# A change to a kernel

A Trainium2 kernel in raw Bass. Each change is traced through the code before it is run; then its result is given, and at the end why.

## The inputs

From the reference program:

~~~python
kernel_name = 'mk_gnn_resnorm_d4_gnn_r64_f66bf6'
~~~

The reference program's inputs, by name, type and shape:

~~~text
x: float32 [100000, 64]
src: int32 [25000]
dst: int32 [25000]
edge_attr_3: float32 [25000, 3]
L0_gnn_Wd1: float32 [3, 64]
L0_gnn_bd1: float32 [64]
L0_gnn_g1: float32 [64]
L0_gnn_b1: float32 [64]
L0_gnn_Wd2: float32 [64, 64]
L0_gnn_bd2: float32 [64]
L0_gnn_g2: float32 [64]
L0_gnn_b2: float32 [64]
L0_gnn_W1: float32 [64, 64]
L0_gnn_W2: float32 [64, 64]
L0_gnn_W3: float32 [64, 64]
L1_gnn_W_l: float32 [64, 64]
L1_gnn_W_r: float32 [64, 64]
L1_gnn_b: float32 [64]
L1_gnn_gamma: float32 [64]
L1_gnn_beta: float32 [64]
L2_gnn_W: float32 [1, 128]
L2_gnn_b: float32 [1]
L3_gnn_W1: float32 [128, 64]
L3_gnn_b1: float32 [128]
L3_gnn_W2: float32 [128, 128]
L3_gnn_b2: float32 [128]
L3_gnn_W3: float32 [64, 128]
L3_gnn_b3: float32 [64]
~~~

## The kernel

This version passes the check below. Parts that the changes do not touch are left out, as marked.

~~~python
import math
import concourse.bass as bass
from concourse import mybir
from contextlib import ExitStack
F32 = mybir.dt.float32
I32 = mybir.dt.int32
BF16 = mybir.dt.bfloat16
F16 = mybir.dt.float16
ALU = mybir.AluOpType
ACT = mybir.ActivationFunctionType
AX = mybir.AxisListType.X
N = 100000
E = 25000
C = 64
H = 128
P = 128
CT = 4
CE = CT * P
ITERS = -(-E // (2 * CE))
EP = ITERS * 2 * CE
NT = EP // P
ST = 10
NODE_ROWS = 8
DN = P * NODE_ROWS
# ... lines 25 to 32 stand in the diff
NODE_PAIRS = D_FULL // 2 + 1
EPS = 1e-5
# ... lines 35 to 40 left out
    def sb(self, name, shape, dt=F32):
        return self.ctx.enter_context(self.nc.sbuf_tensor(name, shape, dt))
    def dram(self, name, shape, dt=F32):
        return self.nc.dram_tensor(name, shape, dt, kind="Internal").ap()
class Stage:
# ... lines 46 to 51 left out
    def sb(self, name, shape, dt=F32):
        return self.ctx.enter_context(self.nc.sbuf_tensor(f"{self.name}_{name}", shape, dt))
    def ps(self, name, shape, dt=F32):
        return self.ctx.enter_context(self.nc.psum_tensor(f"{self.name}_{name}", shape, dt))
    def sem(self, name):
        s = self.nc.alloc_semaphore(f"{self.name}_{name}")
        self.sems.append(s)
        return s
# ... lines 60 to 67 left out
def groups(ap, n):
    return ap.rearrange("p (n f) -> p n f", n=n)
def over(ap, f):
    return ap.unsqueeze(2).to_broadcast([ap.shape[0], ap.shape[1], f])
def row(ap, n):
    return ap.rearrange("(a n) -> a n", a=1)
def build(nc, a, out):
    ctx = ExitStack()
    with ctx:
# ... lines 77 to 80 left out
        k.last = k.sb("last", [P, NT])
# ... lines 82 to 86 left out
        k.dinv = k.sb("dinv", [P, NT])
# ... lines 88 to 134 left out
        update_stage(nc, k)
        with nc.sbuf_tensor("rows", [P, NT * C], F32) as k.rows, nc.sbuf_tensor("dot", [P, NT], F32) as k.dot:
# ... lines 137 to 144 stand in the diff
    v = ap[bass.ds(i, 1)]
    return v.rearrange("a p t f -> (a p) t f")
def index_stage(nc, k, a):
    Q = NT // 2
    with Stage(nc, "ix") as g:
        ends = g.sb("ends", [Q, 6, 2 * P], I32)
        endf = g.sb("endf", [Q, 6, 2 * P])
        told, fore, jump = (g.sb(n, [Q, 2 * P]) for n in ("told", "fore", "jump"))
        marked = g.sem("marked"); wanted_out = g.sem("wanted_out")
        count, cumf, unit, zero_q, root = (g.sb(n, [Q, 2 * P]) for n in ("count", "cumf", "unit", "zero_q", "root"))
        rest = g.sb("rest", [Q, 2 * P])
# ... lines 156 to 162 left out
        dsteps = g.sem("dsteps"); dturned = g.sem("dturned"); dlogs = g.sem("dlogs"); roots_out = g.sem("roots_out")
# ... lines 164 to 170 left out
        dstp = a["dstp"]
# ... lines 172 to 175 left out
                def load(dst, src):
                    sp.dma_start(dst, src).then_inc(loaded, 16)
                    n_loads.append(1)
# ... lines 179 to 368 left out
def reuse(eng, sem, value):
    if not (isinstance(value, int) and value == 0):
        eng.wait_ge(sem, value)
def last_of(j, b):
    return 2 * j + (b + 1)
# ... lines 374 to 707 left out
        self.nc, self.k, self.x, self.first, self.count = nc, k, x, first, count
        F = NODE_ROWS * C
# ... lines 710 to 713 left out
        self.st = [g.sb(f"nst{b}", [P, 3, NODE_ROWS]) for b in range(2)]
# ... lines 715 to 732 left out
    def sp_store(self, sp, i):
        for b in range(2):
            p = self.parts(i, b)
            sp.wait_ge(self.d["norm"], last_of(i, b))
            sp.dma_start(groups(node_rows(self.k.x1, 2 * i + (2 * self.first + b), p), NODE_ROWS // 2), self.twos(b, p))\
                .then_inc(self.x1_out[b], 16)
# ... lines 739 to 744 left out
    def stored(self, sp):
        rest = 1 if self.first + self.count == NODE_PAIRS else 0
        for b in range(2):
            sp.wait_ge(self.x1_out[b], 16 * self.count)
            sp.wait_ge(self.turned_out[b], 16 * (self.count - b * rest))
# ... lines 750 to 821 left out
def attention_stage(nc, k, a):
    with Stage(nc, "at") as g:
        pairs = lambda name, shape, dt=F32: [g.sb(f"{name}{b}", shape, dt) for b in range(2)]
# ... lines 825 to 837 left out
        Q = pairs("Q", [P, 2 * CT * C])
# ... lines 839 to 842 left out
        st = pairs("st", [P, 3, 2 * CT])
# ... lines 844 to 850 left out
        lane = NodeLane(nc, g, k, a["x"], 0, ITERS)
# ... lines 852 to 1147 left out
def ring_count(q, w, per):
    return per // 2 * q + (per // 2 if w else per)
def by_ring(eng, step):
    assert ITERS % 2 == 1
    for q in range(3):
        step(q, q % 2)
    with eng.Fori(0, ITERS // 2 - 1) as j:
        step(2 * j + 3, 1)
        step(2 * j + 4, 0)
# ... lines 1157 to 1163 left out
def again(q):
    return not isinstance(q, int) or q >= 2
# ... lines 1166 to 1177 left out
    def step(q, w, more=True):
# ... lines 1179 to 1199 left out
class DenseLane:
    def __init__(self, nc, g, k, n):
        G, F = NODE_ROWS, NODE_ROWS * C
        self.nc, self.k = nc, k
        sb = lambda name, shape: g.sb(f"{name}{n}", shape)
# ... lines 1205 to 1211 left out
        self.st = sb("st", [P, 8, G])
# ... lines 1213 to 1217 left out
        self.o_out = g.sem(f"o_out{n}")
# ... lines 1219 to 1222 left out
    def sp_load(self, sp, i, w, c):
        if not isinstance(i, int) or i >= 2:
            sp.wait_ge(self.e["mixed2"], i - 1)
        sp.dma_start(self.X[w][:, :], dense_rows(self.k.x1, c)).then_inc(self.x_in[w], 16)
        if not isinstance(c, int) or c < D_FULL:
            sp.dma_start(self.XF[w][:, :], one_block(self.k.x1T, c)).then_inc(self.xf_in[w], 16)
    def sp_store(self, sp, i, c, out):
        sp.wait_ge(self.e["norm4"], i + 1)
        sp.dma_start(dense_rows(out, c), self.O[:, :]).then_inc(self.o_out, 16)
# ... lines 1232 to 1243 left out
    def pe_product(self, pe, i, w, c):
# ... lines 1245 to 1252 left out
    def act_relu(self, act, i):
        e = self.e
        act.wait_ge(e["product"], i + 1)
        reuse(act, e["upright"], i)
        self.nc.scalar.activation(self.U[:, :], self.pY[:, :], ACT.Relu, bias=self.k.col[:, 7:8]).then_inc(e["relu"], 1)
    def act_square(self, act, i):
        e = self.e
        act.wait_ge(e["relu"], i + 1)
        reuse(act, e["sums"], i)
        self.nc.scalar.activation(self.Q[:, :], self.U[:, :], ACT.Square).then_inc(e["sq"], 1)
    def pe_sums(self, pe, i):
# ... lines 1264 to 1269 left out
    def dve_clamp(self, dve, i):
# ... lines 1271 to 1275 left out
    def pe_upright(self, pe, i):
# ... lines 1277 to 1282 left out
    def act_log(self, act, i):
        e, st, s = self.e, self.st, self.nc.scalar
        act.wait_ge(e["clamped"], i + 1)
        reuse(act, e["scaled"], i)
        s.activation(st[:, 1, :], st[:, 0, :], ACT.Ln, scale=2.0 ** 20).then_inc(e["ln"], 1)
    def act_inverse(self, act, i):
        e, st, s = self.e, self.st, self.nc.scalar
        act.wait_ge(e["ln"], i + 1)
        s.activation(st[:, 1, :], st[:, 1, :], ACT.Exp, scale=-0.5, bias=self.k.eps[:, 2:3]).then_inc(e["inv"], 1)
    def dve_scale(self, dve, i):
# ... lines 1293 to 1297 left out
    def dve_mix2(self, dve, i, w):
        e = self.e
        dve.wait_ge(e["scaled"], i + 1)
        reuse(dve, e["sq2"], i)
        self.nc.vector.tensor_tensor(self.Y[:, :], self.T[:, :], self.X[w][:, :], ALU.add).then_inc(e["mixed2"], 1)
    def act_square2(self, act, i):
        e = self.e
        act.wait_ge(e["mixed2"], i + 1)
        reuse(act, e["sumsq2"], i)
        self.nc.scalar.activation(self.R[:, :], self.Y[:, :], ACT.Square).then_inc(e["sq2"], 1)
    def dve_sumsq2(self, dve, i):
# ... lines 1309 to 1313 left out
    def act_log2(self, act, i):
        e, st, s = self.e, self.st, self.nc.scalar
# ... lines 1316 to 1319 left out
    def act_dev2(self, act, i):
        e, st, s = self.e, self.st, self.nc.scalar
        act.wait_ge(e["ln2"], i + 1)
        s.activation(st[:, 3, :], st[:, 3, :], ACT.Exp, scale=-0.5).then_inc(e["dev2"], 1)
    def dve_norm2(self, dve, i, w):
# ... lines 1325 to 1330 left out
    def pe_turn3(self, pe, i, w):
# ... lines 1332 to 1337 left out
    def act_flat3(self, act, i):
        e = self.e
        act.wait_ge(e["turned3"], i + 1)
        reuse(act, e["first"], i)
        self.nc.scalar.activation(self.UF[:, :], self.pH[:, 0, :], ACT.Copy).then_inc(e["flat3"], 1)
    def pe_first(self, pe, i):
# ... lines 1344 to 1348 left out
    def act_hidden(self, act, i):
# ... lines 1350 to 1354 left out
    def pe_second(self, pe, i):
        pe.wait_ge(self.e["hid"], i + 1)
        for h in range(2):
            s = self.nc.tensor.matmul(self.pH[:, h, :], self.k.w2[:, :], self.H1[:, h, :], start=True, stop=True)
        s.then_inc(self.e["second"], 1)
    def act_deeper(self, act, i):
# ... lines 1361 to 1365 left out
    def pe_third(self, pe, i):
# ... lines 1367 to 1372 left out
    def act_zflat(self, act, i):
# ... lines 1374 to 1378 left out
    def pe_zback(self, pe, i):
# ... lines 1380 to 1384 left out
    def dve_max(self, dve, i):
# ... lines 1386 to 1390 left out
    def dve_less(self, dve, i):
# ... lines 1392 to 1396 left out
    def act_exp(self, act, i):
        e = self.e
        act.wait_ge(e["less"], i + 1)
        self.nc.scalar.activation(self.E[:, :], self.E[:, :], ACT.Exp).then_inc(e["exp"], 1)
    def dve_esum(self, dve, i):
        e, v = self.e, self.nc.vector
        dve.wait_ge(e["exp"], i + 1)
        v.tensor_reduce(out=self.st[:, 5, :], in_=groups(self.E[:, :], NODE_ROWS), op=ALU.add, axis=AX)\
            .then_inc(e["esum"], 1)
    def dve_recip(self, dve, i):
        e, v = self.e, self.nc.vector
        dve.wait_ge(e["esum"], i + 1)
        v.reciprocal(self.st[:, 5, :], self.st[:, 5, :]).then_inc(e["erec"], 1)
    def dve_soft(self, dve, i):
        e, G = self.e, NODE_ROWS
        dve.wait_ge(e["erec"], i + 1)
        self.nc.vector.tensor_tensor(groups(self.E[:, :], G), groups(self.E[:, :], G), over(self.st[:, 5, :], C),
                                     ALU.mult).then_inc(e["soft"], 1)
    def dve_mix4(self, dve, i, w):
        e = self.e
        dve.wait_ge(e["soft"], i + 1)
        self.nc.vector.scalar_tensor_tensor(self.E[:, :], self.E[:, :], -1.0 / C, self.X3[w][:, :], ALU.add, ALU.add)\
            .then_inc(e["mixed4"], 1)
    def act_square4(self, act, i):
        e = self.e
        act.wait_ge(e["mixed4"], i + 1)
        reuse(act, e["sumsq4"], i)
        self.nc.scalar.activation(self.Q4[:, :], self.E[:, :], ACT.Square).then_inc(e["sq4"], 1)
    def dve_sumsq4(self, dve, i):
# ... lines 1426 to 1430 left out
    def act_log4(self, act, i):
        e, st, s = self.e, self.st, self.nc.scalar
        act.wait_ge(e["sumsq4"], i + 1)
        reuse(act, e["norm4"], i)
        s.activation(st[:, 7, :], st[:, 6, :], ACT.Ln, scale=1.0 / C, bias=self.k.eps[:, 0:1]).then_inc(e["ln4"], 1)
    def act_dev4(self, act, i):
        e, st, s = self.e, self.st, self.nc.scalar
        act.wait_ge(e["ln4"], i + 1)
        s.activation(st[:, 7, :], st[:, 7, :], ACT.Exp, scale=-0.5).then_inc(e["dev4"], 1)
    def dve_norm4(self, dve, i):
# ... lines 1441 to 1445 left out
class LaneOrder:
    def __init__(self, lane, first, count):
        self.lane, self.first, self.count = lane, first, count
    def of(self, q):
        return tuple(q - d if 0 <= q - d < self.count else None for d in range(3))
    def run(self, eng, step):
        last = self.count - 2 + self.count % 2
# ... lines 1453 to 1459 left out
    def run_queue(self, sp, step):
# ... lines 1461 to 1468 left out
    def load(self, sp, i, w):
        if not isinstance(i, int) or i < self.count:
            self.lane.sp_load(sp, i, w, i + self.first)
    def store(self, sp, i, out):
        if not isinstance(i, int) or 0 <= i < self.count:
# ... lines 1474 to 1479 stand in the diff
        for b in range(2):
            pool.wait_ge(sems["copied"][b], 16 * j)
            gp.tensor_copy(idx[b][:, :], k.pos[:, bass.ds((2 * j + b) * CT, CT)]).then_inc(sems["staged"], 1)
        for b in range(2):
            pool.wait_ge(sems["staged"], last_of(j, b))
            pool.wait_ge(sems["landed"][b], 16 * j + 16)
# ... lines 1486 to 1492 left out
def mean_stage(nc, k, a):
    with Stage(nc, "me") as g:
        pairs = lambda name, shape, dt=F32: [g.sb(f"{name}{b}", shape, dt) for b in range(2)]
        both = lambda name, shape, dt=F32: [pairs(f"{name}{w}", shape, dt) for w in range(2)]
        W = both("W", [P, CT * C])
        X = both("X", [P, CE])
# ... lines 1499 to 1506 left out
        count = NODE_PAIRS - first
        lane = NodeLane(nc, g, k, a["x"], first, count)
# ... lines 1509 to 1522 left out
        def beside(q):
# ... lines 1524 to 1717 left out
def update_stage(nc, k):
    Q2 = NT // 2
    G = 2 * CT
    with Stage(nc, "up") as g:
        pairs = lambda name, shape, dt=F32: [g.sb(f"{name}{b}", shape, dt) for b in range(2)]
        both = lambda name, shape, dt=F32: [pairs(f"{name}{w}", shape, dt) for w in range(2)]
        X = both("X", [P, CE])
# ... lines 1725 to 1727 left out
        Q = pairs("Q", [P, G * C])
# ... lines 1729 to 1733 left out
        st = pairs("st", [P, 5, G])
# ... lines 1735 to 1916 left out
                    v.tensor_tensor(Y[b][:, CT * C:], T[b][:, CT * C:], R[w][b][:, :], ALU.add).then_inc(e["mixed"], 1)
# ... lines 1918 to 1991 left out
def attention2_stage(nc, k):
    Q2 = NT // 2
    G = 2 * CT
    with Stage(nc, "a2") as g:
# ... lines 1996 to 2004 left out
        st = g.sb("st", [P, 2, G])
        more, ahead, behind, cumf, cumb, pre_f, pre_b, zero, lg, mf, mb, top, ex, sf, sb_, al = (
# ... lines 2007 to 2020 left out
        with nc.Block() as block:
            @block.sync
            def _(sp):
                def load(q, w, used=True):
                    if used:
                        sp.wait_ge(e["back"], q - 1)
                    sp.dma_start(groups(D[w][:, :], G), one(by_pair(k.d2), q)).then_inc(own_in[w], 16)
                def store(q, w):
                    sp.wait_ge(e["norm"], q + 1)
                    sp.dma_start(one(by_pair(k.x3), q), groups(X3[w][:, :], G)).then_inc(x3_out[w], 16)
                    sp.wait_ge(e["over"], q + 1)
                    sp.dma_start(one(by_pair(k.d3), q), groups(D3[w][:, :], G)).then_inc(d3_out[w], 16)
# ... lines 2033 to 2090 left out
                def step(q, r, w):
                    if q is not None:
                        turn(q, w)
                        back(q, w)
# ... lines 2095 to 2115 left out
            def _(dve):
# ... lines 2117 to 2199 left out
                def total(q, b):
# ... lines 2201 to 2205 left out
                def step(q, r, w):
# ... lines 2207 to 2215 left out
                    if r is not None:
# ... lines 2217 to 2219 left out
                        v.tensor_tensor(groups(X3[1 - w][:, :], G), groups(pB[1 - w][:, :], G), over(st[:, 1, :], C),
                                        ALU.mult).then_inc(e["norm"], 1)
                    if q is not None:
                        total(q, 1)
                    if r is not None:
                        dve.wait_ge(e["norm"], r + 1)
                        if not isinstance(r, int) or r >= 2:
                            dve.wait_ge(d3_out[1 - w], ring_uses(r, 1 - w, 16) - 16)
                        v.tensor_tensor(groups(D3[1 - w][:, :], G), groups(X3[1 - w][:, :], G),
                                        over(k.dinv[:, bass.ds(r * G, G)], C), ALU.mult).then_inc(e["over"], 1)
                by_step(dve, step)
def gcn1_stage(nc, k, out):
    with Stage(nc, "g1") as g:
        pairs = lambda name, shape, dt=F32: [g.sb(f"{name}{b}", shape, dt) for b in range(2)]
# ... lines 2234 to 2237 left out
        HS = pairs("HS", [P, CT * H])
        HD = pairs("HD", [P, CT * H])
# ... lines 2240 to 2246 stand in the diff
        e = {n: g.sem(n) for n in ("starts", "turned", "flat", "product_s", "summed", "product_d", "relu_s", "done_d")}
        with nc.Block() as block:
# ... lines 2249 to 2254 left out
            def _(sp):
# ... lines 2256 to 2267 left out
                def store(q):
# ... lines 2269 to 2393 left out
            def _(dve):
# ... lines 2395 to 2413 left out
                def step(q, w, x, y, z):
# ... lines 2415 to 2435 left out
                    if x is not None:
                        lane.dve_sumsq2(dve, x)
                    if z is not None:
                        lane.dve_norm4(dve, z)
                    done(q, 1)
# ... lines 2441 to 2447 stand in the diff
        W = both("W", [P, CT * H])
        D = both("D", [P, CT * H])
# ... lines 2450 to 2453 left out
        HS = pairs("HS", [P, CE])
        HD = pairs("HD", [P, CE])
# ... lines 2456 to 2463 stand in the diff
        e = {n: g.sem(n) for n in ("starts", "turned_s", "turned_d", "flat_s", "summed", "joined",
                                   "product_s", "product_d", "relu_s", "relu_d", "third_s", "third_d", "z_s", "z_d")}
        with nc.Block() as block:
# ... lines 2467 to 2472 left out
            def _(sp):
                def own_rows(q, w, used=True):
                    for b in range(2):
# ... lines 2476 to 2481 left out
                        sp.dma_start(rr[w][b][:, :], k.roots[:, bass.ds(i * CE, CE)]).then_inc(own_in[w][b], 16)
                def store(q):
# ... lines 2484 to 2488 left out
                            .then_inc(zd_out[b], 16)
                def step(q, w):
# ... lines 2491 to 2504 stand in the diff
            @block.tensor
            def _(pe):
                t = nc.tensor
                b2 = k.parts[:, H:2 * H]
                def turn_d(q, w, b):
                    pe.wait_ge(own_in[w][b], ring_count(q, w, 32))
# ... lines 2511 to 2514 left out
                def turn_s(q, w, b):
                    pe.wait_ge(got[w][b], ring_count(q, w, 16 * CT))
# ... lines 2517 to 2527 left out
                def third(q, b, h, pt, ready, done):
                    pe.wait_ge(e[ready], last_of(q, b))
                    for n in range(CT):
# ... lines 2531 to 2566 stand in the diff
                s.preload_act_table_set(LN_EXP)
# ... lines 2568 to 2578 left out
                def copy_s(q, b):
# ... lines 2580 to 2624 stand in the diff
                v.memset(S[1][:, :], 0.0).then_inc(e["starts"], 1)
                dve.wait_ge(e["starts"], 1)
                def scan(q, b):
                    at = bass.ds((2 * q + b) * CE, CE)
# ... lines 2629 to 2640 left out
                def scale(q, b):
                    dve.wait_ge(e["third_d"], last_of(q, b))
                    reuse(dve, zd_out[b], 16 * q)
# ... lines 2644 to 2679 stand in the diff
        W = both("W", [P, CE])
        X3 = both("X3", [P, CT * C])
        rr = both("rr", [9, CE], BF16)
        F = both("F", [P, CT * C])
        T = pairs("T", [P, CE])
        O = pairs("O", [P, CT * C])
        Q = pairs("Q", [P, CT * C])
        st = pairs("st", [P, 5, CT])
# ... lines 2688 to 2698 stand in the diff
                                   "esum", "erec", "soft", "mixed", "sq", "sumsq", "ln", "dev", "norm")}
        with nc.Block() as block:
            @block.gpsimd
            def _(pool):
                in_tables, in_out = pool.to_reg(2 * EP - 1), pool.to_reg(N - 1)
                def scatter(q, w):
# ... lines 2705 to 2710 stand in the diff
                            nc.gpsimd.indirect_dma_start(
                                out=out, out_offset=bass.IndirectOffsetOnAxis(ap=ways[w][:, c:c + 1], axis=0),
                                in_=F[w][b][:, t * C:(t + 1) * C], in_offset=None,
                                bounds_check=in_out, oob_is_err=False).then_inc(scattered[w][b], 16)
                        if b == 0 and not (isinstance(q, int) and q == ITERS - 1):
                            if not isinstance(q, int) or q >= 1:
                                for h in range(2):
                                    pool.wait_ge(scattered[1 - w][h], ring_count(q - 1, 1 - w, 16 * CT))
                            stage_columns(nc, ways, 1 - w, k.put, sent, q + 1)
# ... lines 2720 to 2726 stand in the diff
                    scatter(2 * j + 2, 0)
                scatter(ITERS - 2, 1)
                scatter(ITERS - 1, 0)
                for b in range(2):
                    pool.wait_ge(scattered[0][b], 16 * CT * (ITERS // 2 + 1))
                    pool.wait_ge(scattered[1][b], 16 * CT * (ITERS // 2))
            @block.sync
            def _(sp):
# ... lines 2735 to 2746 left out
                def rest(q, w):
                    for b in range(2):
                        if again(q):
                            sp.wait_ge(e["mixed"], 2 * q + (b - 3))
                        sp.dma_start(groups(X3[w][b][:, :], CT), one(by_chunk(k.x3), 2 * q + b))\
                            .then_inc(x3_in[w][b], 16)
                def step(q, w):
                    more = not isinstance(q, int) or q + 2 < ITERS
                    if more:
                        load(q + 2, w)
                    beside.load(sp, q + 2, w)
# ... lines 2758 to 2774 stand in the diff
                pe.wait_ge(e["starts"], 3)
                b3 = k.parts[:, 2 * H:2 * H + C]
                def turn(q, w, b):
                    pe.wait_ge(got[w][b], ring_count(q, w, 16 * CT))
                    pe.wait_ge(own_in[w][b], ring_count(q, w, 32))
# ... lines 2780 to 2784 left out
                def total(q, w, b):
# ... lines 2786 to 2795 left out
                def step(q, w, x, y, z):
# ... lines 2797 to 2808 left out
                    if y is not None:
                        lane.pe_second(pe, y)
                    total(q, w, 0)
                    if y is not None:
                        lane.pe_third(pe, y)
# ... lines 2814 to 2820 stand in the diff
                s.preload_act_table_set(LN_EXP)
# ... lines 2822 to 2825 left out
                def keep(q, b):
                    act.wait_ge(e["totals"], last_of(q, b))
                    s.activation(G3[:, bass.ds((2 * q + b) * (CT * C), CT * C)], pO[b][:, :], ACT.Copy)\
                        .then_inc(e["kept"], 1)
                def step(q, w, x, y, z):
# ... lines 2831 to 2853 left out
                    if z is not None:
                        lane.act_log4(act, z)
                        lane.act_dev4(act, z)
                    if x is not None:
                        lane.act_log2(act, x)
                    keep(q, 0)
# ... lines 2860 to 2881 stand in the diff
                O4 = lambda b: groups(O[b][:, :], CT)
# ... lines 2883 to 2896 left out
                def step(q, w, x, y, z):
# ... lines 2898 to 2912 left out
                    if z is not None:
                        lane.dve_sumsq4(dve, z)
                    if x is not None:
                        lane.dve_sumsq2(dve, x)
                    if z is not None:
# ... lines 2918 to 2962 stand in the diff
        a, b = DenseLane(nc, g, k, 0), DenseLane(nc, g, k, 1)
        W = g.sb("W", [P, G * C])
        V = [g.sb(f"V{h}", [P, CT * C]) for h in range(2)]
# ... lines 2966 to 2973 stand in the diff
            step(2, 1, 0, 0)
            with eng.Fori(0, pairs // 2 - 2) as j:
# ... lines 2976 to 2981 left out
        with nc.Block() as block:
            @block.gpsimd
            def _(pool):
                bound = pool.to_reg(2 * EP - 1)
                def keep(q, h):
                    pool.wait_ge(got[h], 16 * CT * q + 16 * CT)
                    nc.gpsimd.tensor_copy(k.rows[:, bass.ds(q * (G * C) + h * CT * C, CT * C)], V[h][:, :])\
                        .then_inc(kept[h], 1)
# ... lines 2990 to 3016 left out
                keep(ITERS - 1, 1)
# ... lines 3018 to 3030 stand in the diff
                    load(2 * j + 4, 0)
                    store(2 * j)
                    load(2 * j + 5, 1)
                    store(2 * j + 1)
# ... lines 3035 to 3037 left out
                sp.wait_ge(a.o_out, 16 * pairs)
                sp.wait_ge(b.o_out, 16 * pairs)
            @block.tensor
            def _(pe):
                def step(q, r, s, w):
# ... lines 3043 to 3050 stand in the diff
                        b.pe_zback(pe, s)
                        a.pe_zback(pe, s)
# ... lines 3053 to 3223 left out
~~~

## The check

Each version is built for the chip and then run in the instruction-level simulator with its race detector on. The run must end, and the outputs must be finite and agree with the reference within bounds. A version can fail by a data race, a semaphore race, a deadlock, NaN or inf, wrong values, a read of memory that it has not written, or a refusal by the build. The simulator fills memory that was never written with NaN and refuses most reads of bytes that still belong to an earlier tile.

## Change 1, to the kernel above

~~~diff
--- before.py
+++ after.py
@@ -25,8 +25,9 @@
 D_FULL = N // DN
 D_REST = (N - D_FULL * DN) // NODE_ROWS
 D_ITERS = D_FULL // 2
-BLOCKS_G1, BLOCKS_G2, BLOCKS_OU = 23, 22, 23
-BLOCKS_BESIDE = BLOCKS_G1 + BLOCKS_G2 + BLOCKS_OU
+BLOCKS_G1, BLOCKS_OU = 21, 47
+FIRST_OU = D_FULL - BLOCKS_OU
+FIRST_G1 = FIRST_OU - BLOCKS_G1
 NONE = 1 << 20
 BEFORE = P + 1
 QUARTER = -(-2 * ITERS // 4)
@@ -137,8 +138,8 @@
             dense_stage(nc, k, out)
             attention2_stage(nc, k)
         gcn1_stage(nc, k, out)
-        gcn2_stage(nc, k, out)
-        output_stage(nc, k, out)
+        gcn2_stage(nc, k)
+        output_stage(nc, k, a, out)
 def by_chunk(ap):
     return ap.rearrange("(i t p) f -> i p t f", t=CT, p=P)
 def one(ap, i):
@@ -1474,6 +1475,37 @@
             self.lane.sp_store(sp, i, i + self.first, out)
     def stored(self, eng):
         eng.wait_ge(self.lane.o_out, 16 * self.count)
+class LateOrder(LaneOrder):
+    def run_late(self, eng, step, late):
+        last = 2 * ITERS
+        assert ITERS % 2 == 1 and self.count % 2 == 1 and ITERS + 4 < self.count < last - 1
+        for q in range(3):
+            step(q, q % 2, *self.of(q))
+        with eng.Fori(0, (ITERS - 3) // 2) as j:
+            step(2 * j + 3, 1, 2 * j + 3, 2 * j + 2, 2 * j + 1)
+            step(2 * j + 4, 0, 2 * j + 4, 2 * j + 3, 2 * j + 2)
+        for q in range(ITERS, ITERS + 2):
+            late(q - ITERS, q % 2, *self.of(q))
+        with eng.Fori(0, (self.count - ITERS - 2) // 2) as j:
+            late(2 * j + 2, 1, 2 * j + (ITERS + 2), 2 * j + (ITERS + 1), 2 * j + ITERS)
+            late(2 * j + 3, 0, 2 * j + (ITERS + 3), 2 * j + (ITERS + 2), 2 * j + (ITERS + 1))
+        for q in range(self.count, last):
+            late(q - ITERS, q % 2, *self.of(q))
+    def queue_late(self, sp, step, late):
+        for q in range(2):
+            step(q, q)
+        with sp.Fori(0, (ITERS - 5) // 2) as j:
+            step(2 * j + 2, 0)
+            step(2 * j + 3, 1)
+        for q in range(ITERS - 3, ITERS):
+            step(q, q % 2)
+        for q in range(ITERS, ITERS + 2):
+            late(q, q % 2, q - ITERS)
+        with sp.Fori(0, (self.count - ITERS - 4) // 2) as j:
+            late(2 * j + (ITERS + 2), 1, 2 * j + 2)
+            late(2 * j + (ITERS + 3), 0, 2 * j + 3)
+        for q in range(self.count - 2, 2 * ITERS):
+            late(q, q % 2, q - ITERS)
 def override_rows(nc, pool, k, table, width, idx, landing, sems, trips, bound):
     gp = nc.gpsimd
     with pool.Fori(0, trips) as j:
@@ -2240,7 +2272,7 @@
         pA = [g.ps(f"pA{b}", [P, CE]) for b in range(2)]
         pB = [g.ps(f"pB{b}", [P, CT * H]) for b in range(2)]
         lane = DenseLane(nc, g, k, 7)
-        beside = LaneOrder(lane, 0, BLOCKS_G1)
+        beside = LaneOrder(lane, FIRST_G1, BLOCKS_G1)
         got, own_in = ([g.pair(f"{n}{w}_") for w in range(2)] for n in ("got", "own_in"))
         hs_out = g.pair("hs_out"); hd_out = g.pair("hd_out")
         cols = pairs("cols", [P, 2 * CT], I32); staged = g.sem("staged"); passed = g.sem("passed")
@@ -2441,7 +2473,7 @@
                     if x is not None:
                         lane.dve_norm2(dve, x, w)
                 beside.run(dve, step)
-def gcn2_stage(nc, k, out):
+def gcn2_stage(nc, k):
     with Stage(nc, "g2") as g:
         pairs = lambda name, shape, dt=F32: [g.sb(f"{name}{b}", shape, dt) for b in range(2)]
         both = lambda name, shape, dt=F32: [pairs(f"{name}{w}", shape, dt) for w in range(2)]
@@ -2456,8 +2488,6 @@
         Z = pairs("Z", [P, 2 * CT * C])
         pS = [g.ps(f"pS{b}", [P, CE]) for b in range(2)]
         pD = [g.ps(f"pD{b}", [P, CE]) for b in range(2)]
-        lane = DenseLane(nc, g, k, 7)
-        beside = LaneOrder(lane, BLOCKS_G1, BLOCKS_G2)
         got, own_in = ([g.pair(f"{n}{w}_") for w in range(2)] for n in ("got", "own_in"))
         zs_out = g.pair("zs_out"); zd_out = g.pair("zd_out")
         cols = pairs("cols", [P, 2 * CT], I32); staged = g.sem("staged"); passed = g.sem("passed")
@@ -2491,14 +2521,14 @@
                     more = not isinstance(q, int) or q + 2 < ITERS
                     if more:
                         own_rows(q + 2, w)
-                    beside.load(sp, q + 2, w)
                     store(q)
-                    beside.store(sp, q - 2, out)
                 for q in range(2):
                     own_rows(q, q, used=False)
-                    beside.load(sp, q, q)
-                beside.run_queue(sp, step)
-                beside.stored(sp)
+                with sp.Fori(0, ITERS // 2 - 1) as j:
+                    step(2 * j, 0)
+                    step(2 * j + 1, 1)
+                for q in range(ITERS - 3, ITERS):
+                    step(q, q % 2)
                 for b in range(2):
                     sp.wait_ge(zs_out[b], 16 * ITERS)
                     sp.wait_ge(zd_out[b], 16 * ITERS)
@@ -2531,36 +2561,20 @@
                         i = t.matmul(pt[b][:, n * C:n * C + C], h[b][:, n * P:n * P + P], k.w3[:, :],
                                      start=True, stop=True)
                     i.then_inc(e[done], 1)
-                def step(q, w, x, y, z):
-                    if x is not None:
-                        lane.pe_product(pe, x, w, None)
+                def step(q, w):
                     turn_s(q, w, 0)
                     turn_s(q, w, 1)
-                    if y is not None:
-                        lane.pe_turn3(pe, y, 1 - w)
                     turn_d(q, w, 0)
                     turn_d(q, w, 1)
                     second_s(q, 0)
-                    if y is not None:
-                        lane.pe_first(pe, y)
                     second_s(q, 1)
-                    if x is not None:
-                        lane.pe_sums(pe, x)
                     second_d(q, w, 0)
-                    if y is not None:
-                        lane.pe_second(pe, y)
-                    if x is not None:
-                        lane.pe_upright(pe, x)
                     third(q, 0, HS, pS, "relu_s", "third_s")
                     third(q, 1, HS, pS, "relu_s", "third_s")
                     second_d(q, w, 1)
-                    if y is not None:
-                        lane.pe_third(pe, y)
                     third(q, 0, HD, pD, "relu_d", "third_d")
                     third(q, 1, HD, pD, "relu_d", "third_d")
-                    if y is not None:
-                        lane.pe_zback(pe, y)
-                beside.run(pe, step)
+                by_ring(pe, step)
             @block.scalar
             def _(act):
                 s = nc.scalar
@@ -2580,45 +2594,16 @@
                     act.wait_ge(e["third_s"], last_of(q, b))
                     reuse(act, zs_out[b], 16 * q)
                     s.activation(Z[b][:, CT * C:], pS[b][:, 0:CT * C], ACT.Copy).then_inc(e["z_s"], 1)
-                def step(q, w, x, y, z):
-                    if x is not None:
-                        lane.act_relu(act, x)
+                def step(q, w):
                     flat(q, 0)
                     flat(q, 1)
-                    if y is not None:
-                        lane.act_flat3(act, y)
-                    if x is not None:
-                        lane.act_square(act, x)
-                    if y is not None:
-                        lane.act_hidden(act, y)
-                    if x is not None:
-                        lane.act_log(act, x)
                     relu_s(q, 0)
-                    if z is not None:
-                        lane.act_exp(act, z)
                     relu_s(q, 1)
-                    if x is not None:
-                        lane.act_inverse(act, x)
                     relu_d(q, 0)
-                    if y is not None:
-                        lane.act_deeper(act, y)
                     relu_d(q, 1)
-                    if z is not None:
-                        lane.act_square4(act, z)
-                    if x is not None:
-                        lane.act_square2(act, x)
-                    if y is not None:
-                        lane.act_zflat(act, y)
-                    if x is not None:
-                        lane.act_log2(act, x)
                     copy_s(q, 0)
                     copy_s(q, 1)
-                    if x is not None:
-                        lane.act_dev2(act, x)
-                    if z is not None:
-                        lane.act_log4(act, z)
-                        lane.act_dev4(act, z)
-                beside.run(act, step)
+                by_ring(act, step)
             @block.vector
             def _(dve):
                 v = nc.vector
@@ -2644,36 +2629,15 @@
                     v.tensor_tensor(groups(Z[b][:, 0:CT * C], CT), groups(pD[b][:, 0:CT * C], CT),
                                     over(k.dinv2[:, bass.ds((2 * q + b) * CT, CT)], C), ALU.mult)\
                         .then_inc(e["z_d"], 1)
-                def step(q, w, x, y, z):
+                def step(q, w):
                     scan(q, 0)
-                    if z is not None:
-                        lane.dve_max(dve, z)
                     join(q, 0)
                     scan(q, 1)
-                    if z is not None:
-                        lane.dve_less(dve, z)
                     join(q, 1)
-                    if x is not None:
-                        lane.dve_clamp(dve, x)
-                        lane.dve_scale(dve, x)
-                    if z is not None:
-                        lane.dve_esum(dve, z)
-                        lane.dve_recip(dve, z)
-                        lane.dve_soft(dve, z)
-                        lane.dve_mix4(dve, z, w)
-                    if x is not None:
-                        lane.dve_mix2(dve, x, w)
-                        lane.dve_sumsq2(dve, x)
-                    if z is not None:
-                        lane.dve_sumsq4(dve, z)
                     scale(q, 0)
                     scale(q, 1)
-                    if x is not None:
-                        lane.dve_norm2(dve, x, w)
-                    if z is not None:
-                        lane.dve_norm4(dve, z)
-                beside.run(dve, step)
-def output_stage(nc, k, out):
+                by_ring(dve, step)
+def output_stage(nc, k, a, out):
     with Stage(nc, "ou") as g:
         pairs = lambda name, shape, dt=F32: [g.sb(f"{name}{b}", shape, dt) for b in range(2)]
         both = lambda name, shape, dt=F32: [pairs(f"{name}{w}", shape, dt) for w in range(2)]
@@ -2688,11 +2652,15 @@
         twice = g.sb("twice", [P, C])
         G3 = g.sb("G3", [P, NT * C])
         cols = pairs("cols", [P, 2 * CT], I32); ways = pairs("ways", [P, 2 * CT], I32)
+        ends_of = g.sb("ends_of", [1, ITERS], I32)
+        share, whole = g.sb("share", [1, ITERS]), g.sb("whole", [1, ITERS])
+        needed = g.sb("needed", [1, ITERS], I32)
+        ends_in = g.sem("ends_in"); told = g.sem("told"); copied = g.sem("copied")
         staged = g.sem("staged"); sent = g.sem("sent"); passed = g.sem("passed")
         pA = [g.ps(f"pA{b}", [P, CE]) for b in range(2)]
         pO = [g.ps(f"pO{b}", [P, CT * C]) for b in range(2)]
         lane = DenseLane(nc, g, k, 7)
-        beside = LaneOrder(lane, BLOCKS_G1 + BLOCKS_G2, BLOCKS_OU)
+        beside = LateOrder(lane, FIRST_OU, BLOCKS_OU)
         got, own_in, x3_in, scattered = ([g.pair(f"{n}{w}_") for w in range(2)]
                                          for n in ("got", "own_in", "x3_in", "scattered"))
         e = {n: g.sem(n) for n in ("starts", "turned", "flat", "summed", "totals", "kept", "max", "less", "scaled", "exp",
@@ -2705,6 +2673,14 @@
                     pool.wait_ge(sent, q + 1)
                     for b in range(2):
                         pool.wait_ge(e["norm"], last_of(q, b))
+                        if again(q):
+                            pool.wait_ge(scattered[w][b], ring_count(q, w, 16 * CT) - 16 * CT)
+                        nc.gpsimd.tensor_copy(F[w][b][:, :], G3[:, bass.ds((2 * q + b) * (CT * C), CT * C)])\
+                            .then_inc(copied, 1)
+                    blocks = nc.gpsimd.value_load(needed[0:1, bass.ds(q, 1)], min_val=16, max_val=16 * BLOCKS_OU)
+                    pool.wait_ge(lane.o_out, blocks)
+                    for b in range(2):
+                        pool.wait_ge(copied, last_of(q, b))
                         pool.sem_inc(passed, 1)
                         for t in range(CT):
                             c = b * CT + t
@@ -2720,7 +2696,7 @@
                 gather_loop(nc, pool, k, cols, staged, passed, k.t5, lambda w, b, t: ends(W[w][b])[:, t, 0, :],
                             e["turned"], got, in_tables)
                 stage_columns(nc, ways, 0, k.put, sent, 0)
-                beside.stored(pool)
+                pool.wait_ge(told, 8)
                 scatter(0, 0)
                 with pool.Fori(0, ITERS // 2 - 1) as j:
                     scatter(2 * j + 1, 1)
@@ -2758,17 +2734,21 @@
                     if more:
                         row_in(q + 2, w)
                     beside.store(sp, q - 2, out)
+                def late(q, w, f):
+                    beside.load(sp, q + 2, w)
+                    if not isinstance(f, int) or f + 2 < ITERS:
+                        rest(f + 2, 1 - w)
+                    beside.store(sp, q - 2, out)
+                sp.dma_start(ends_of[:, :], a["dstp"][BEFORE:BEFORE + EP].rearrange("(a q e) -> a q e", a=1, q=ITERS)
+                             [:, :, 2 * CE - 1], allow_slow_non_contiguous=True).then_inc(ends_in, 16)
+                rest(0, 0)
+                rest(1, 1)
                 for q in range(2):
                     load(q, q, used=False)
                     row_in(q, q, used=False)
                     beside.load(sp, q, q)
-                beside.run_queue(sp, step)
-                rest(0, 0)
-                rest(1, 1)
-                with sp.Fori(0, ITERS // 2 - 1) as j:
-                    rest(2 * j + 2, 0)
-                    rest(2 * j + 3, 1)
-                rest(ITERS - 1, 0)
+                beside.queue_late(sp, step, late)
+                beside.stored(sp)
             @block.tensor
             def _(pe):
                 t = nc.tensor
@@ -2814,7 +2794,22 @@
                     total(q, w, 1)
                     if y is not None:
                         lane.pe_zback(pe, y)
-                beside.run(pe, step)
+                def late(f, w, x, y, z):
+                    if x is not None:
+                        lane.pe_product(pe, x, w, None)
+                    if y is not None:
+                        lane.pe_turn3(pe, y, 1 - w)
+                    if x is not None:
+                        lane.pe_sums(pe, x)
+                    if y is not None:
+                        lane.pe_first(pe, y)
+                    if x is not None:
+                        lane.pe_upright(pe, x)
+                    if y is not None:
+                        lane.pe_second(pe, y)
+                        lane.pe_third(pe, y)
+                        lane.pe_zback(pe, y)
+                beside.run_late(pe, step, late)
             @block.scalar
             def _(act):
                 s = nc.scalar
@@ -2860,22 +2855,53 @@
                     if x is not None:
                         lane.act_dev2(act, x)
                     keep(q, 1)
-                def finish(q, w):
-                    for b in range(2):
-                        act.wait_ge(e["scaled"], last_of(q, b))
+                def soft(f):
+                    for b in range(2):
+                        act.wait_ge(e["scaled"], last_of(f, b))
                         s.activation(O[b][:, :], O[b][:, :], ACT.Exp).then_inc(e["exp"], 1)
-                    for b in range(2):
-                        act.wait_ge(e["mixed"], last_of(q, b))
+                def squares(f):
+                    for b in range(2):
+                        act.wait_ge(e["mixed"], last_of(f, b))
                         s.activation(Q[b][:, :], O[b][:, :], ACT.Square).then_inc(e["sq"], 1)
-                    for b in range(2):
-                        act.wait_ge(e["sumsq"], last_of(q, b))
+                def spread(f):
+                    for b in range(2):
+                        act.wait_ge(e["sumsq"], last_of(f, b))
                         s.activation(st[b][:, 3, :], st[b][:, 3, :], ACT.Ln, scale=1.0 / C, bias=k.eps[:, 0:1])\
                             .then_inc(e["ln"], 1)
                     for b in range(2):
-                        act.wait_ge(e["ln"], last_of(q, b))
+                        act.wait_ge(e["ln"], last_of(f, b))
                         s.activation(st[b][:, 4, :], st[b][:, 3, :], ACT.Exp, scale=-0.5).then_inc(e["dev"], 1)
-                beside.run(act, step)
-                by_two(act, finish)
+                def late(f, w, x, y, z):
+                    if x is not None:
+                        lane.act_relu(act, x)
+                        lane.act_square(act, x)
+                    if y is not None:
+                        lane.act_flat3(act, y)
+                    if z is not None:
+                        lane.act_exp(act, z)
+                    soft(f)
+                    if y is not None:
+                        lane.act_hidden(act, y)
+                    if x is not None:
+                        lane.act_log(act, x)
+                        lane.act_inverse(act, x)
+                    if z is not None:
+                        lane.act_square4(act, z)
+                    if y is not None:
+                        lane.act_deeper(act, y)
+                    if x is not None:
+                        lane.act_square2(act, x)
+                    squares(f)
+                    if y is not None:
+                        lane.act_zflat(act, y)
+                    if z is not None:
+                        lane.act_log4(act, z)
+                        lane.act_dev4(act, z)
+                    if x is not None:
+                        lane.act_log2(act, x)
+                        lane.act_dev2(act, x)
+                    spread(f)
+                beside.run_late(act, step, late)
             @block.vector
             def _(dve):
                 v = nc.vector
@@ -2918,45 +2944,90 @@
                         lane.dve_norm4(dve, z)
                     if x is not None:
                         lane.dve_norm2(dve, x, w)
-                def finish(q, w):
-                    part = lambda b: groups(G3[:, bass.ds((2 * q + b) * (CT * C), CT * C)], CT)
-                    for b in range(2):
-                        dve.wait_ge(e["kept"], last_of(q, b))
-                        v.tensor_reduce(out=st[b][:, 0, :], in_=part(b), op=ALU.max, axis=AX).then_inc(e["max"], 1)
-                    for b in range(2):
-                        dve.wait_ge(e["max"], last_of(q, b))
-                        reuse(dve, e["norm"], 2 * q)
-                        v.tensor_tensor(O4(b), part(b), over(st[b][:, 0, :], C), ALU.subtract).then_inc(e["less"], 1)
-                    for b in range(2):
-                        dve.wait_ge(e["less"], last_of(q, b))
-                        v.tensor_tensor(O4(b), O4(b), over(k.dinv[:, bass.ds((2 * q + b) * CT, CT)], C),
+                part = lambda f, b: groups(G3[:, bass.ds((2 * f + b) * (CT * C), CT * C)], CT)
+                def top(f):
+                    for b in range(2):
+                        dve.wait_ge(e["kept"], last_of(f, b))
+                        v.tensor_reduce(out=st[b][:, 0, :], in_=part(f, b), op=ALU.max, axis=AX).then_inc(e["max"], 1)
+                    for b in range(2):
+                        dve.wait_ge(e["max"], last_of(f, b))
+                        reuse(dve, e["norm"], 2 * f)
+                        v.tensor_tensor(O4(b), part(f, b), over(st[b][:, 0, :], C), ALU.subtract).then_inc(e["less"], 1)
+                def by_degree(f):
+                    for b in range(2):
+                        dve.wait_ge(e["less"], last_of(f, b))
+                        v.tensor_tensor(O4(b), O4(b), over(k.dinv[:, bass.ds((2 * f + b) * CT, CT)], C),
                                         ALU.mult).then_inc(e["scaled"], 1)
-                    for b in range(2):
-                        dve.wait_ge(e["exp"], last_of(q, b))
+                def total(f):
+                    for b in range(2):
+                        dve.wait_ge(e["exp"], last_of(f, b))
                         v.tensor_reduce(out=st[b][:, 1, :], in_=O4(b), op=ALU.add, axis=AX).then_inc(e["esum"], 1)
                     for b in range(2):
-                        dve.wait_ge(e["esum"], last_of(q, b))
+                        dve.wait_ge(e["esum"], last_of(f, b))
                         v.reciprocal(st[b][:, 2, :], st[b][:, 1, :]).then_inc(e["erec"], 1)
-                    for b in range(2):
-                        dve.wait_ge(e["erec"], last_of(q, b))
+                def mix(f, w):
+                    for b in range(2):
+                        dve.wait_ge(e["erec"], last_of(f, b))
                         v.tensor_tensor(O4(b), O4(b), over(st[b][:, 2, :], C), ALU.mult).then_inc(e["soft"], 1)
                     for b in range(2):
-                        dve.wait_ge(e["soft"], last_of(q, b))
-                        dve.wait_ge(x3_in[w][b], ring_count(q, w, 16))
+                        dve.wait_ge(e["soft"], last_of(f, b))
+                        dve.wait_ge(x3_in[w][b], ring_count(f, w, 16))
                         v.scalar_tensor_tensor(O[b][:, :], O[b][:, :], -1.0 / C, X3[w][b][:, :], ALU.add, ALU.add)\
                             .then_inc(e["mixed"], 1)
-                    for b in range(2):
-                        dve.wait_ge(e["sq"], last_of(q, b))
+                def sumsq(f):
+                    for b in range(2):
+                        dve.wait_ge(e["sq"], last_of(f, b))
                         v.tensor_reduce(out=st[b][:, 3, :], in_=groups(Q[b][:, :], CT), op=ALU.add, axis=AX)\
                             .then_inc(e["sumsq"], 1)
-                    for b in range(2):
-                        dve.wait_ge(e["dev"], last_of(q, b))
-                        if again(q):
-                            dve.wait_ge(scattered[w][b], ring_count(q, w, 16 * CT) - 16 * CT)
-                        v.tensor_tensor(groups(F[w][b][:, :], CT), O4(b), over(st[b][:, 4, :], C), ALU.mult)\
-                            .then_inc(e["norm"], 1)
-                beside.run(dve, step)
-                by_two(dve, finish)
+                def norm(f):
+                    for b in range(2):
+                        dve.wait_ge(e["dev"], last_of(f, b))
+                        v.tensor_tensor(part(f, b), O4(b), over(st[b][:, 4, :], C), ALU.mult).then_inc(e["norm"], 1)
+                def late(f, w, x, y, z):
+                    if z is not None:
+                        lane.dve_max(dve, z)
+                        lane.dve_less(dve, z)
+                    top(f)
+                    if x is not None:
+                        lane.dve_clamp(dve, x)
+                    by_degree(f)
+                    if z is not None:
+                        lane.dve_esum(dve, z)
+                        lane.dve_recip(dve, z)
+                        lane.dve_soft(dve, z)
+                        lane.dve_mix4(dve, z, w)
+                    total(f)
+                    if x is not None:
+                        lane.dve_scale(dve, x)
+                        lane.dve_mix2(dve, x, w)
+                    mix(f, 1 - w)
+                    if z is not None:
+                        lane.dve_sumsq4(dve, z)
+                    if x is not None:
+                        lane.dve_sumsq2(dve, x)
+                    if z is not None:
+                        lane.dve_norm4(dve, z)
+                    sumsq(f)
+                    if x is not None:
+                        lane.dve_norm2(dve, x, w)
+                    norm(f)
+                dve.wait_ge(ends_in, 16)
+                v.tensor_scalar(share[:, :], ends_of[:, :], 1.0 / DN, None, ALU.mult).then_inc(told, 1)
+                dve.wait_ge(told, 1)
+                v.tensor_copy(needed[:, :], share[:, :]).then_inc(told, 1)
+                dve.wait_ge(told, 2)
+                v.tensor_copy(whole[:, :], needed[:, :]).then_inc(told, 1)
+                dve.wait_ge(told, 3)
+                v.tensor_tensor(share[:, :], whole[:, :], share[:, :], ALU.is_gt).then_inc(told, 1)
+                dve.wait_ge(told, 4)
+                v.tensor_tensor(whole[:, :], whole[:, :], share[:, :], ALU.subtract).then_inc(told, 1)
+                dve.wait_ge(told, 5)
+                v.tensor_scalar(whole[:, :], whole[:, :], 16.0, 16.0 - 16.0 * FIRST_OU, ALU.mult, ALU.add).then_inc(told, 1)
+                dve.wait_ge(told, 6)
+                v.tensor_scalar(whole[:, :], whole[:, :], 16.0, 16.0 * BLOCKS_OU, ALU.max, ALU.min).then_inc(told, 1)
+                dve.wait_ge(told, 7)
+                v.tensor_copy(needed[:, :], whole[:, :]).then_inc(told, 1)
+                beside.run_late(dve, step, late)
 def dense_stage(nc, k, out):
     G = NODE_ROWS
     with Stage(nc, "de") as g:
@@ -2966,8 +3037,10 @@
         cols = [g.sb(f"cols{w}", [P, G], I32) for w in range(2)]
         got, kept = g.pair("got"), g.pair("kept")
         staged = g.sem("staged"); passed = g.sem("passed"); weighed = g.sem("weighed"); dotted = g.sem("dotted")
-        pairs = (D_FULL + 1 - BLOCKS_BESIDE) // 2
-        assert (D_FULL + 1 - BLOCKS_BESIDE) % 2 == 0 and pairs % 2 == 1
+        pairs = (FIRST_G1 + 1) // 2
+        assert (FIRST_G1 + 1) % 2 == 0 and pairs % 2 == 1
+        def second(i):
+            return D_FULL if isinstance(i, int) and i == pairs - 1 else 2 * i + 1
         def run(eng, step):
             step(0, None, None, 0)
             step(1, 0, None, 1)
@@ -3018,13 +3091,11 @@
             @block.sync
             def _(sp):
                 def load(i, w):
-                    a.sp_load(sp, i, w, 2 * i + BLOCKS_BESIDE)
-                    b.sp_load(sp, i, w, 2 * i + (BLOCKS_BESIDE + 1))
+                    a.sp_load(sp, i, w, 2 * i)
+                    b.sp_load(sp, i, w, second(i))
                 def store(i):
-                    a.sp_store(sp, i, 2 * i + BLOCKS_BESIDE, out)
-                    if isinstance(i, int) and i == pairs - 1:
-                        sp.wait_ge(a.o_out, 16 * pairs)
-                    b.sp_store(sp, i, 2 * i + (BLOCKS_BESIDE + 1), out)
+                    a.sp_store(sp, i, 2 * i, out)
+                    b.sp_store(sp, i, second(i), out)
                 for i in range(4):
                     load(i, i % 2)
                 with sp.Fori(0, pairs // 2 - 2) as j:
@@ -3043,8 +3114,8 @@
                     if q is not None:
                         if isinstance(q, int) and q == pairs - 1:
                             b.pe_turn(pe, q, w)
-                        b.pe_product(pe, q, w, 2 * q + (BLOCKS_BESIDE + 1))
-                        a.pe_product(pe, q, w, 2 * q + BLOCKS_BESIDE)
+                        b.pe_product(pe, q, w, second(q))
+                        a.pe_product(pe, q, w, 2 * q)
                     if r is not None:
                         b.pe_turn3(pe, r, 1 - w)
                     if s is not None:
~~~

### Trace

1. Hunks in order.
- Constants: 21 blocks in g1, 47 in ou, none in g2; `FIRST_OU`, `FIRST_G1`.
- Calls: g2 loses `out`, ou gains `a`.
- `LateOrder`: `run_late` and `queue_late`.
- g1: `LaneOrder(lane, FIRST_G1, BLOCKS_G1)`.
- g2: lane removed, `by_ring` and a plain queue loop used.
- ou buffers: `ends_of`, `share`, `whole`, `needed`, all [1,25]; semaphores `ends_in`, `told`, `copied`.
- ou pool: copies G3 to F, reads `needed`, waits on `o_out`.
- ou sync, tensor, scalar and vector: `finish` becomes `late`, mixed with lane work; norm writes into G3.
- dense: blocks 2i and `second(i)`; one `a.o_out` wait dropped.

2. Constants. ITERS = 25, EP = 25600, D_FULL = 97. FIRST_OU = 50 and FIRST_G1 = 29. Dense `pairs` = 15, odd, so its assert holds. Lane a takes 0, 2, ..., 28; lane b takes 1, ..., 27 and `second(14)` = 97. g1 takes 29..49 and ou takes 50..96. Each block 0..97 is computed once.

3. Does dropping `sp.wait_ge(a.o_out, 16 * pairs)` let two stores overlap? The old last pair was 96 and 97. If the partial last block is a full tile ending at N, these share rows. The new last pair is 28 and 97, which are far apart. Block 96 is stored in ou, after dense has waited for both `o_out` totals. `dense_rows` is left out; under either reading no overlap is unordered.

4. Does `second` pick the wrong branch? A register i yields 2i+1. The last pair was already compared as an int (`isinstance(i, int) and i == pairs - 1`). So `sp_load` sees c = 97 and skips XF, and `pe_turn` still runs at q = 14. The final load call is left out.

5. g1 with count 21. `last` = 21-2+1 = 20, the same as for the former 22. `of(23)` and `of(24)` give three Nones, which the printed guards take. The loop bodies of `run` and `run_queue` are left out, so their bounds cannot be read; they are written on `count`.

6. g2. `by_ring` runs 0, 1, 2, then 11 trips covering 3..24. The queue runs 0..21, then 22, 23, 24. It loads q+2 up to 24, since 23+2 fails `< ITERS`. Every waiter on lane semaphores is removed along with its producers on all engines.

7. `run_late`. The assert reads 29 < 47 < 49. Steps are 0..24; late q is 25, 26, then 10 trips for 27..46, then 47, 48, 49. f runs 0..24. At q = 47, x is None, y = 46, z = 45; at 48, z = 46; at 49, all None. Parity: q = 25 has w = 1, and `mix(f, 1 - w)` uses slot 0 for f = 0, matching `rest(0, 0)`.

8. `queue_late`. Steps 0, 1, 10 trips for 2..21, then 22..24; late 25, 26, 9 trips for 27..44, then 45..49. Register loads reach 46 at most; int 47 is refused. Stores reach block 46 at q = 48. `rest(f + 2, 1 - w)` reaches 24 at f = 22, slot 0. Its wait, mixed ≥ 2q+b-3, is 1 for q = 2, b = 0, exactly the release of chunk pair 0.

9. Can the engines lock in one late iteration? ACT squares x, so PE sums x; DVE has done less z, top f and clamp x. Then `by_degree` frees ACT `soft`, whose exp z already ran. PE first y frees hidden y; clamp x frees upright x; second y frees deeper y. DVE total f, scale, mix2 and mix f free square2 and squares f. DVE sumsq4 and sumsq2 precede norm4, so log4, dev4 and log2 can all run. DVE sumsq f frees spread, which frees norm f. No arrow points back. SP at step q waits for mixed2(q), mixed(f) and norm4(q-2), all reached without a transfer from that same step. Nothing on DVE waits for `scattered` any longer, so a slow pool cannot close a cycle.

10. Reuse of O, Q and st. Top f waits for norm ≥ 2f before writing O, so both halves of f-1 have ended. Norm f-1 waited for dev, which followed ln, sumsq and sq, freeing Q and st[3]. st[4] is rewritten only after sumsq f, itself behind norm f-1. st[0], st[1] and st[2] are each freed by the less, erec and soft waits.

11. G3 and F. `keep` writes G3(f), top waits for kept, and the subtract reads it into O. Norm overwrites the same part much later. The pool waits for norm at `last_of(q, b)` before copying. F[w][b] is rewritten at q = 2 only after 64+64-64 = 64 on `scattered`. The scatters wait for copied at `last_of(q, b)`. Both ends of the pool copy are SBUF, so it is legal for GpSimd.

12. The block threshold. `ends_of` takes dstp at 129+1024q+1023; the view is [1,25], matching the tile. DVE waits for `ends_in` ≥ 16. The share d/1024 is exact in fp32. Whichever way the int cast rounds, `is_gt` removes an upward rounding, leaving floor. Then 16·floor - 784 is clamped to 16..752, inside the `value_load` range. For d in block 50 it is 16; for block 96 it is 752; the padding and block 97 clamp to 752. Each DVE step has its own `told` wait, and the pool waits for 8.

13. Does `o_out` ≥ 16(k+1) prove block k landed? The Trainium skill's DMA page warns that two DMAs in flight on one semaphore break this. O is a single buffer. Norm4 of block i must be held until store i-1 finishes, and SP waits for norm4 before each store, so one is in flight. The hold inside `dve_norm4` is left out.

14. Could a scatter reach rows beyond its threshold? Only if dstp were not ascending; the segment scans with `last` indicate it is. Nor does the scatter count as touching all of `out` in evidence here: the four scatters of one half of a pair already run with no wait between them.

15. Lane PSUM. Late PE puts sums before first and upright before second. Waits inside `pe_sums` and `pe_zback` are left out; step 9 shows that a wait on less z would be met.

16. Space. The four [1,25] tiles add a few hundred bytes per partition at most, and g2 shrinks by a lane.

17. Forecast: no fault is reached on the printed lines. The riskiest new access is the indirect scatter into `out` while SP still stores later blocks; `pool.wait_ge(lane.o_out, blocks)` closes it, given sorted dstp. Residual risk lies in that ordering and in the builder taking a loaded register as a wait value. The version is expected to pass.

Verdict before the run: it passes the check (chance of passing: 77 in 100).

### Result

The version passed the check. It also gave the right result on a Trainium2 chip.

## Why change 1 passed

A near version failed with a semaphore race:

~~~text
SemaphoreRace: Pool (I-15274) waits for semaphore $110 ou_o_out7 >= 750, which can be met part-way through SP (I-15666) (incremented it to 752): on hardware the wait may pass before all of it has landed.
~~~

From that version to this one:

~~~diff
--- before.py
+++ after.py
@@ -2654,5 +2654,5 @@
         cols = pairs("cols", [P, 2 * CT], I32); ways = pairs("ways", [P, 2 * CT], I32)
         ends_of = g.sb("ends_of", [1, ITERS], I32)
-        share = g.sb("share", [1, ITERS])
+        share, whole = g.sb("share", [1, ITERS]), g.sb("whole", [1, ITERS])
         needed = g.sb("needed", [1, ITERS], I32)
         ends_in = g.sem("ends_in"); told = g.sem("told"); copied = g.sem("copied")
@@ -2697,5 +2697,5 @@
                             e["turned"], got, in_tables)
                 stage_columns(nc, ways, 0, k.put, sent, 0)
-                pool.wait_ge(told, 3)
+                pool.wait_ge(told, 8)
                 scatter(0, 0)
                 with pool.Fori(0, ITERS // 2 - 1) as j:
@@ -3013,10 +3013,19 @@
                     norm(f)
                 dve.wait_ge(ends_in, 16)
-                v.tensor_scalar(share[:, :], ends_of[:, :], 16.0 / DN, 16.0 - 16.0 * FIRST_OU, ALU.mult, ALU.add)\
-                    .then_inc(told, 1)
+                v.tensor_scalar(share[:, :], ends_of[:, :], 1.0 / DN, None, ALU.mult).then_inc(told, 1)
                 dve.wait_ge(told, 1)
-                v.tensor_scalar(share[:, :], share[:, :], 16.0, 16.0 * BLOCKS_OU, ALU.max, ALU.min).then_inc(told, 1)
+                v.tensor_copy(needed[:, :], share[:, :]).then_inc(told, 1)
                 dve.wait_ge(told, 2)
-                v.tensor_copy(needed[:, :], share[:, :]).then_inc(told, 1)
+                v.tensor_copy(whole[:, :], needed[:, :]).then_inc(told, 1)
+                dve.wait_ge(told, 3)
+                v.tensor_tensor(share[:, :], whole[:, :], share[:, :], ALU.is_gt).then_inc(told, 1)
+                dve.wait_ge(told, 4)
+                v.tensor_tensor(whole[:, :], whole[:, :], share[:, :], ALU.subtract).then_inc(told, 1)
+                dve.wait_ge(told, 5)
+                v.tensor_scalar(whole[:, :], whole[:, :], 16.0, 16.0 - 16.0 * FIRST_OU, ALU.mult, ALU.add).then_inc(told, 1)
+                dve.wait_ge(told, 6)
+                v.tensor_scalar(whole[:, :], whole[:, :], 16.0, 16.0 * BLOCKS_OU, ALU.max, ALU.min).then_inc(told, 1)
+                dve.wait_ge(told, 7)
+                v.tensor_copy(needed[:, :], whole[:, :]).then_inc(told, 1)
                 beside.run_late(dve, step, late)
 def dense_stage(nc, k, out):
~~~

The place most easily broken is the register-valued wait `pool.wait_ge(lane.o_out, blocks)`, which lets Pool scatter into `out` while SP still stores later blocks. `o_out` rises by 16 per store, so only multiples of 16 mark a finished store. The Trainium skill's DMA page says the same: wait for multiples of 16, since an intermediate value does not tell which bytes have landed.

The near version scaled the raw index by `16.0 / DN`, kept the fraction of a block, and copied the result to int. Its threshold is about d/64 - 784. The message reports 750, which corresponds to d near 98176, in block 95. SP's store that raises the semaphore to 752 can meet that wait part-way, so the checker reports a semaphore race.

The passing version scales by `1.0 / DN`, casts, and uses `ALU.is_gt` and the subtract to remove any upward rounding. Only then does it multiply by 16 and clamp to 16..752. Every result is 16·floor(d/1024) - 784 or a clamp bound, and both bounds are multiples of 16. For block 95 it is 736, exactly the end of that block's own store. The wait on `told` becomes 8 to match the eight DVE increments. The deciding rule comes from the message and the skill page.

The trace in hindsight. The forecast was right. Step 12 decided it: it derived 16·floor - 784, clamped to 16..752, and showed that `is_gt` makes either rounding direction safe. Step 13 cited the shared-semaphore hazard but not that one. Step 13 rested on the left-out `dve_norm4`, step 15 on `pe_sums` and `pe_zback`, step 5 on the loop bodies of `run` and `run_queue`, and step 14 on sorted `dstp`. The pass settles that the builder takes a loaded register as a wait value, and that the index order holds for the inputs run. Unsorted inputs: not run.

To carry over. When a wait on a DMA semaphore takes a computed value, check that every value it can take, after casts and clamps, is a whole multiple of the DMA's increment of 16, with the rounding to whole transfers done before the multiply.
